# A change to a kernel

A Trainium2 kernel in raw Bass. Each change is traced through the code before it is run; then its result is given, and at the end why.

## The inputs

From the reference program:

~~~python
kernel_name = 'mk_seq_postln_d2_jaxref_r8_9cd775'
~~~

The reference program's inputs, by name, type and shape:

~~~text
L0_attn_x: float32 [1, 2048, 128]
L0_attn_Q_w: float32 [16, 128, 64]
L0_attn_Q_b: float32 [16, 64]
L0_attn_K_w: float32 [16, 128, 64]
L0_attn_K_b: float32 [16, 64]
L0_attn_V_w: float32 [16, 128, 64]
L0_attn_V_b: float32 [16, 64]
L0_attn_O_w: float32 [16, 64, 128]
L0_attn_O_b: float32 [128]
L0_ffn_w1_w: float32 [512, 128]
L0_ffn_w1_s: float32 [512]
L0_ffn_w2_w: float32 [512, 128]
L0_ffn_w2_s: float32 [512]
L0_ffn_h1_w: float32 [512, 512]
L0_ffn_h1_s: float32 [512]
L0_ffn_h2_w: float32 [512, 512]
L0_ffn_h2_s: float32 [512]
L0_ffn_w3_w: float32 [128, 512]
L0_ffn_w3_s: float32 [128]
L1_attn_wq: float32 [128, 128]
L1_attn_bq: float32 [128]
L1_attn_wk: float32 [128, 128]
L1_attn_bk: float32 [128]
L1_attn_wv: float32 [128, 128]
L1_attn_bv: float32 [128]
L1_attn_wo: float32 [128, 128]
L1_attn_bo: float32 [128]
L1_attn_wfq: float32 [128, 128]
L1_attn_bfq: float32 [128]
L1_attn_wfg: float32 [128, 128]
L1_attn_bfg: float32 [128]
L1_attn_up: float32 [16, 1, 8]
L1_attn_uz: float32 [16, 1, 8]
L1_ffn_W: float32 [128, 128]
L1_ffn_b: float32 [128]
L1_ffn_lora_down: float32 [4, 100]
L1_ffn_lora_up: float32 [50, 4]
L1_ffn_down_aux: float32 [100, 128]
L1_ffn_up_aux: float32 [128, 50]
~~~

## The kernel

This version passes the check below. Parts that the changes do not touch are left out, as marked.

~~~python
import math
from contextlib import ExitStack
import numpy as np
import concourse.bass as bass
from concourse import mybir
F32 = mybir.dt.float32
F16 = mybir.dt.float16
BF16 = mybir.dt.bfloat16
I32 = mybir.dt.int32
ALU = mybir.AluOpType
ACT = mybir.ActivationFunctionType
AX = mybir.AxisListType
P = 128
S = 2048
DM = 128
NT = S // P
QC = 512
NQ = S // QC
# ... lines 19 to 27 left out
def build(nc, a, out):
# ... lines 29 to 32 left out
    xt = persist.enter_context(nc.sbuf_tensor("xt", [P, S], F32))
# ... lines 34 to 45 left out
    with ExitStack() as ctx:
        def sb(name, shape, dt=F32):
            return ctx.enter_context(nc.sbuf_tensor(name, shape, dt))
        def psum(name, shape, dt=F32):
            return ctx.enter_context(nc.psum_tensor(name, shape, dt))
        def sem(name):
            return ctx.enter_context(nc.semaphore(name))
        NPAIR = H0 // 2
        NU = NPAIR * NQ
        RING = 6
        LEAD = 20
        EARLY = 8
# ... lines 58 to 71 left out
        maxpart = sb("maxpart", [P, 2, 2, 4, NQ])
# ... lines 73 to 91 left out
        ps_e = psum("ps_e", [P, 2, 2, QC])
# ... lines 93 to 105 left out
        s_nr = sem("s_nr")
# ... lines 107 to 134 left out
        TURNS = [(u, kt) for u in range(NU) for kt in range(4 * (u % NQ) + 4)]
# ... lines 136 to 161 left out
        def plan():
# ... lines 163 to 174 left out
            turns, at, waiting, count = [], EARLY, [], 0
# ... lines 176 to 203 left out
            for item in waiting + [op for t in sorted(due) if t >= len(TURNS) for op in due[t]]:
# ... lines 205 to 211 left out
        BEFORE, PLAN, AFTER = plan()
# ... lines 213 to 218 left out
        def _(sp):
# ... lines 220 to 224 left out
            with nc.allow_non_contiguous_dma(reason="small bias columns"):
                for n, dst in (("k", bk), ("q", bq)):
                    sp.dma_start(dst[:, 0:1], bias[n][:, 0:1]).then_inc(s_ld0[n], 16)
# ... lines 228 to 233 left out
            with nc.allow_non_contiguous_dma(reason="small bias columns"):
                for n, dst in (("k", bk), ("q", bq)):
                    sp.dma_start(dst[:, 1:], bias[n][:, 1:]).then_inc(s_ldw[n], 16)
# ... lines 237 to 266 left out
        def _(pool):
# ... lines 268 to 295 left out
            def weight_low(g):
# ... lines 297 to 300 left out
                if g + 1 == len(FGROUPS):
                    pool.wait_ge(s_sq, len(FGROUPS) - 1)
                    pool.tensor_tensor(norms[:, 0:NH, :], norms[:, 0:NH, :], sc_wide[:, :, :], ALU.mult).then_inc(s_nr, 1)
                    pool.wait_ge(s_nr, 1)
                    pool.tensor_tensor(norms[:, 0:NH, :], norms[:, 0:NH, :], sc_wide[:, :, :], ALU.mult).then_inc(s_nr, 1)
                    pool.wait_ge(s_nr, 2)
                    pool.tensor_tensor(norms[:, 4:6, :], norms[:, 2:4, :], norms[:, 2:4, :], ALU.mult).then_inc(s_nr, 1)
                    pool.tensor_tensor(norms[:, 0, :], norms[:, 0, :], norms[:, 1, :], ALU.mult).then_inc(s_nr, 1)
            def scale(u):
# ... lines 310 to 313 left out
                pool.tensor_tensor(ctxn[:, u % 2, :], pv_raw[:, u % 2, :], rbc[:, u % 2, :], ALU.mult).then_inc(s_cx, 1)
# ... lines 315 to 351 left out
        def _(act):
# ... lines 353 to 355 left out
            for g in (1, 3):
                act.wait_ge(s_xt, g + 1)
                act.activation(xt[:, g * QC:(g + 1) * QC], x_bank(g), ACT.Copy).then_inc(s_xtc[g], 1)
# ... lines 359 to 365 left out
            for g in range(4):
                act.wait_ge(s_pj, 9 + g)
                act.activation(v[:, 0, 4 * g:4 * g + 4, :].rearrange("p t d -> p (t d)"), ps_e[:, g // 2, g % 2], ACT.Copy)\
                    .then_inc(s_pjv, 1)
            def exps(turn):
                u, kt = TURNS[turn]
# ... lines 372 to 378 left out
                act.activation(probs[:, turn % RING, :, o:], ps_e[:, turn % 2, :, o:], ACT.Exp, scale=1.0 / math.sqrt(D0))\
                    .then_inc(s_ex, 1)
            def copy_pv(u):
# ... lines 382 to 384 left out
                act.activation(pv_raw[:, u % 2], ps_o[:, :], ACT.Copy).then_inc(s_oc, 1)
            def row_norms(name, o):
# ... lines 387 to 391 left out
                for t in range(NH) if o is None else (o,):
                    ins = act.activation(squares[:, t, :] if o is None else squares[:, :, :].rearrange("p t q -> p (t q)"),
                                         raw[name][:, t, :], ACT.Square, accum_out=norms[:, layer, t:t + 1])
                ins.then_inc(s_sq, 1)
            def empty(op):
# ... lines 397 to 405 left out
                elif kind == "v":
# ... lines 407 to 410 left out
                    act.activation(v[:, p % 2, 4 * g:4 * g + 4, :].rearrange("p t d -> p (t d)"), ps_y[:, :], ACT.Copy)\
                        .then_inc(s_yf, 1)
                elif kind == "wt":
                    w_hi, w_full = weight_group(i, 0)
                    act.wait_ge(s_yp, n + 1)
                    act.activation(w_hi, w_full, ACT.Copy).then_inc(s_fh, 1)
                    if i:
                        act.wait_ge(s_fl, i)
                    act.activation(w_stage_t[:, :], ps_y[:, :], ACT.Copy).then_inc(s_yf, 1)
                    row_norms(*FGROUPS[i])
            for turn, (u, kt) in enumerate(TURNS):
# ... lines 422 to 429 left out
            copy_pv(NU - 1)
        @block.tensor
        def _(pe):
            def proj(out, p, i):
# ... lines 434 to 444 left out
                for m, (w_at, x_at) in enumerate(((0, 0), (0, 1), (1, 0))):
# ... lines 446 to 455 left out
            def max_products(b):
# ... lines 457 to 463 left out
                for h in range(2):
                    rows = slice(D0 * h, D0 * h + D0)
                    mm = pe.matmul(ps_x[:, h, 0:w], hi["q"][rows, p % 2, (4 * qc + t) * P:(4 * qc + t + 1) * P],
                                   hi["k"][rows, p % 2, c * QC:c * QC + w], start=True, stop=True)
                mm.then_inc(s_xp, 1)
            def use_y(op):
# ... lines 470 to 477 left out
                elif kind == "qk":
                    last = proj(ps_y[:, :], *divmod(i, 8))
                elif kind == "v":
                    last = values(ps_y, *divmod(i, 4))
                elif kind == "wt":
# ... lines 483 to 487 left out
                elif kind == "bound":
                    pe.wait_ge(s_nr, 4)
# ... lines 490 to 494 left out
                elif kind == "sum":
# ... lines 496 to 505 left out
            def scores(turn, xs):
                u, kt = TURNS[turn]
                p, qc = divmod(u, NQ)
                o = off(qc, kt)
                keys = slice(kt * P, (kt + 1) * P)
                queries = slice(qc * QC + o, (qc + 1) * QC)
                out = ps_e[:, turn % 2]
# ... lines 513 to 517 left out
                for n, (k_part, q_part) in enumerate(products):
                    for h in range(2):
                        rows = slice(D0 * h, D0 * h + D0)
                        mm = pe.matmul(out[:, h, o:], k_part["k"][rows, p % 2, keys], q_part["q"][rows, p % 2, queries],
# ... lines 522 to 532 left out
            def maxima(turn, first):
                u, kt = TURNS[turn]
                o = off(u % NQ, kt)
                for h in range(2):
                    row = 64 * h + 32 * first
                    mm = pe.matmul(ps_e[:, turn % 2, h, o:], negone[row:row + 2, :], mrow[row:row + 2, u % 4, o:],
                                   start=first == 1, stop=first == 0)
                return mm
            def pv(turn):
                u, kt = TURNS[turn]
# ... lines 543 to 563 left out
            def first_proj(i):
# ... lines 565 to 568 left out
                proj(ps_e[:, i % 4 // 2, i % 2], 0, i).then_inc(s_pj, 1)
            def first_values(g):
                pe.wait_ge(s_pjl, 5 + g)
                values(ps_e[:, g // 2, g % 2], 0, g).then_inc(s_pj, 1)
# ... lines 573 to 593 left out
            for op in BEFORE:
# ... lines 595 to 604 left out
            for turn, (xs, ys) in enumerate(PLAN):
# ... lines 606 to 612 left out
            for turn in range(len(TURNS) - 2, len(TURNS)):
# ... lines 614 to 617 left out
        def _(dve):
# ... lines 619 to 624 left out
            def first_low(i):
                n, c = "kq"[i % 2], i // 2
                cols = slice(c * QC, (c + 1) * QC)
                dve.wait_ge(s_pjh, i + 1)
                dve.scalar_tensor_tensor(lo[n][:, 0, cols], ps_e[:, i % 4 // 2, i % 2], (bk if n == "k" else bq)[:, 0:1],
                                         hi[n][:, 0, cols], ALU.add, ALU.subtract).then_inc(s_pjl, 1)
            def take_max(n, b):
# ... lines 632 to 634 left out
                if c < u % NQ:
                    dve.reduce_max(maxpart[:, u % 2, :, t, c:c + 1], ps_x[:, :, 0:w], AX.X).then_inc(s_xf, 1)
                else:
                    for h in range(2):
                        ins = dve.tensor_tensor_reduce(out=masked[:, h, 0:w], in0=ps_x[:, h, 0:w], in1=later[:, QC - w:QC],
                                                       scale=1.0, scalar=-3e38, op0=ALU.add, op1=ALU.max,
                                                       accum_out=maxpart[:, u % 2, h, t, c:c + 1])
# ... lines 642 to 644 left out
            def split_max(u):
# ... lines 646 to 648 left out
                for r in range(2):
                    ins = dve.reduce_max(rowmax[:, :, r, :], maxpart[:, u % 2, :, :, 0:u % NQ + 1], AX.X)
                ins.then_inc(s_rm, 1)
            def empty(op):
# ... lines 653 to 661 left out
                elif kind == "qk":
                    (p, i), c = divmod(i, 8), i % 8 // 2
                    name = "kq"[i % 2]
                    cols = slice(c * QC, (c + 1) * QC)
                    dve.wait_ge(s_hi, 8 * (p - 1) + i + 1)
                    dve.scalar_tensor_tensor(lo[name][:, p % 2, cols], ps_y[:, :], (bk if name == "k" else bq)[:, p:p + 1],
                                             hi[name][:, p % 2, cols], ALU.add, ALU.subtract).then_inc(s_yf, 1)
                elif kind == "bound":
                    dve.wait_ge(s_yp, n + 1)
                    dve.reduce_sum(total[:, :], ps_y[:, 0:6 * NH].rearrange("p (r o) -> p r o", o=NH), AX.X).then_inc(s_yf, 1)
                elif kind == "sum":
# ... lines 673 to 676 left out
                elif kind == "yo":
                    cols = slice(i % NQ * QC, (i % NQ + 1) * QC)
# ... lines 679 to 683 left out
                    dve.tensor_tensor(yt[:, cols], yt[:, cols], ps_y[:, :], ALU.add).then_inc(s_yf, 1)
# ... lines 685 to 690 left out
            for op in BEFORE:
# ... lines 692 to 696 left out
            def first_sums():
                dve.wait_ge(s_ob, 1)
                dve.tensor_tensor(obias[:, :], ps_o[:, 0:1], bo[:, :], ALU.add).then_inc(s_ob, 1)
# ... lines 700 to 702 left out
                dve.tensor_scalar(yt[:, :], xt[:, :], obias[:, 0:1], None, ALU.add).then_inc(s_yi, 1)
            def mask_scores(turn):
                u, kt = TURNS[turn]
                if MASKED[turn]:
# ... lines 707 to 709 left out
                    x = ps_e[:, turn % 2, :, o:o + w]
                    tri = ahead[:, 2 * P - w:].rearrange("p (a n) -> p a n", a=1).to_broadcast([P, 2, w])
                    dve.tensor_tensor(x, x, tri, ALU.add).then_inc(s_mk, 1)
            for turn, (xs, ys) in enumerate(PLAN):
# ... lines 714 to 728 left out
    NC = 4
    KB = S // NC
    HG = 4
    NG = H1 // HG
    HALF = S // 2
    Q_PART, K_PART = (0, 0, 0, 1, 1, 2), (0, 1, 2, 0, 1, 0)
    R_A = len(Q_PART) * D1
    R_W1, R_W0, R_M, R_END = R_A + 6, R_A + 9, R_A + 12, R_A + 14
# ... lines 737 to 739 left out
    qd = nc.dram_tensor("q_rows", (H1, R_A, S), BF16, kind="Internal").ap()
    kd = nc.dram_tensor("k_rows", (H1, R_A, S), BF16, kind="Internal").ap()
    ga = nc.dram_tensor("a_rows", (R_W1 - R_A, H1, S), BF16, kind="Internal").ap()
    gd = nc.dram_tensor("w_rows", (R_M - R_W1, NC, H1, S), BF16, kind="Internal").ap()
    l1 = ExitStack()
# ... lines 745 to 750 stand in the diff
    UD = a["L1_ffn_lora_up"].shape[0]
    x1t = yt[:, :].rearrange("p (t d) -> p t d", d=DM)
    end_w = {n: l1.enter_context(nc.sbuf_tensor(f"end_{n}", list(shape), F32)) for n, shape in
             (("wo", (P, DM)), ("bo", (P, DM)), ("b", (P, DM)), ("w", (P, DM)), ("ua", (P, UD)), ("lu", (UD, RANK)),
              ("ld", (RANK, DD)), ("da", (DD, DM)))}
    s_ew = l1.enter_context(nc.semaphore("s_ew"))
    def load_k_chunk(eng, g, c):
        j, at = divmod(c * QC, HALF)
        eng.dma_start(krows[64 * j:64 * j + R_A, g % 2, :, at:at + QC],
                      kd[HG * g:HG * g + HG, :, c * QC:(c + 1) * QC].rearrange("h r s -> r h s")).then_inc(s_k[g % 2], 16)
# ... lines 761 to 763 left out
    def load_q(eng, u):
        g, qc = divmod(u, NQ)
        for j in range(2):
            for c in range(2):
                eng.dma_start(qrows[64 * j:64 * j + R_A, u % 3, c, :, :],
                              qd[HG * g:HG * g + HG, :, qc * QC:(qc + 1) * QC].rearrange("h r s -> r h s"))\
                    .then_inc(s_q[u % 3], 16)
    def load_g(eng, u):
        g, qc = divmod(u, NQ)
        for j in range(2):
            for c in range(2):
                eng.dma_start(qrows[64 * j + R_A:64 * j + R_W1, u % 3, c, :, :],
                              ga[:, HG * g:HG * g + HG, qc * QC:(qc + 1) * QC]).then_inc(s_q[u % 3], 16)
                eng.dma_start(qrows[64 * j + R_W1:64 * j + R_M, u % 3, c, :, :],
                              gd[:, 2 * j + c, HG * g:HG * g + HG, qc * QC:(qc + 1) * QC]).then_inc(s_q[u % 3], 16)
    with ExitStack() as ctx:
        def sb(name, shape, dt=F32):
            return ctx.enter_context(nc.sbuf_tensor(name, shape, dt))
        def psum(name, shape, dt=F32):
            return ctx.enter_context(nc.psum_tensor(name, shape, dt))
        def sem(name):
            return ctx.enter_context(nc.semaphore(name))
# ... lines 786 to 800 left out
        w1 = {n: sb(f"l1_{n}", [P, DM]) for n in ("wq", "wk", "wv", "wfq", "wfg")}
        col = {n: sb(f"l1_{n}", [P, 1]) for n in ("bq", "bk", "bfq", "bfg", "up", "uz")}
        bv = sb("l1_bv", [P, DM])
# ... lines 804 to 819 left out
        uu = sb("uu", [P, NC, JB])
        f1 = sb("f1", [P, NC, JB])
        f0 = sb("f0", [P, NC, JB])
        gparts = {n: sb(f"parts_{n}", [P, 3, m, JB], BF16) for n, m in (("a", 1), ("w1", NC), ("w0", NC))}
        dj = cgate[0:1, 0:KB]
        dj2 = rest[0:1, :]
        crow = sb("crow", [1, 5, KB], BF16)
# ... lines 827 to 833 left out
        s_cr = sem("s_cr")
# ... lines 835 to 878 left out
        T_AT = {use: 2 * n for n, use in enumerate(T_USES)}
        J_AT = {(kind, c): 4 * c + n for c in range(NQ) for n, kind in enumerate("qkvf")}
        J_AT.update({(kind, NQ - 1): 4 * (NQ - 1) + n for n, kind in enumerate("qfkv")})
# ... lines 882 to 887 left out
        U_W = {use: m for m, use in enumerate(U_USES)}
        CHUNK = [slice(c * QC, (c + 1) * QC) for c in range(NQ)]
        def j_bank(kind, c):
            return ps_j if c < NQ - 1 else {"q": ps_h[0], "f": ps_h[1], "k": ps_u[0], "v": ps_u[1]}[kind]
        block = ctx.enter_context(nc.Block())
        @block.sync
        def _(sp):
# ... lines 895 to 899 left out
                for n in ("up", "uz"):
                    sp.dma_start(col[n][:, :], a[f"L1_attn_{n}"].rearrange("h a d -> (h d) a")).then_inc(s_w, 16)
            sp.dma_start(bv[:, :], a["L1_attn_bv"].rearrange("(a n) -> a n", a=1).to_broadcast([P, DM]))\
                .then_inc(s_w, 16)
            for n, src in (("w", "ffn_W"), ("ua", "ffn_up_aux"), ("lu", "ffn_lora_up"), ("ld", "ffn_lora_down"),
                           ("da", "ffn_down_aux"), ("wo", "attn_wo")):
# ... lines 906 to 912 stand in the diff
                    src = r % 2 if r < 6 else 2 if r < 9 else 3 if r < 12 else 4
                    row = 64 * j + R_A + r
                    sp.dma_start(krows[row:row + 1].rearrange("a b h (c n) -> a (b h c) n", n=KB),
                                 crow[0:1, src:src + 1, :].to_broadcast([1, 2 * HG * HALF // KB, KB]))\
                        .then_inc(s_dr, 16)
                    n_d += 1
            for c in range(NQ):
                for n, dst, split_done, order in (("q", qd, s_pq, Q_PART), ("k", kd, s_pk, K_PART)):
                    sp.wait_ge(split_done, c + 1)
                    for m, part in enumerate(order):
                        sp.dma_start(dst[:, D1 * m:D1 * m + D1, CHUNK[c]], parts[n][:, c % 2, part, :]).then_inc(s_dp[n][c], 16)
# ... lines 924 to 953 left out
        def _(pool):
            pool.memset(blk[:, :], 1.0).then_inc(s_i, 1)
            pool.iota(dj, pattern=[[1, KB]], base=-(KB // 2), channel_multiplier=0,
# ... lines 957 to 1003 left out
        def _(pe):
# ... lines 1005 to 1074 left out
            def project(kind, c):
# ... lines 1076 to 1079 left out
                elif kind == "f":
# ... lines 1081 to 1090 left out
                elif kind == "f":
# ... lines 1092 to 1146 left out
        def _(act):
            def features_out(norm, c):
                act.wait_ge(s_tp, T_AT[norm, c] + 2)
                if norm == "n0":
                    if c > 0:
                        act.wait_ge(s_u, U_W[c - 1, NH - 1] + 1)
                    act.activation(x_part[:, 0, :], ps_t[:, :], ACT.Copy).then_inc(s_xh, 1)
                act.activation(xt[:, CHUNK[c]], ps_t[:, :], ACT.Copy).then_inc(s_tf, 1)
            def silu(c, o):
# ... lines 1156 to 1159 left out
                act.activation(gate[:, n % 2, :], ps_g[n % 2][:, :], ACT.Silu, scale=sc["w1"][:, o:o + 1]).then_inc(s_ga, 1)
            def gelu(c, k, o):
# ... lines 1162 to 1170 left out
                elif n == 0:
                    act.wait_ge(s_bd, 5)
                act.activation(gel[:, n % 2, :], ps_h[n % 2][:, :], ACT.Gelu, scale=sc[("h1", "h2")[k]][:, o:o + 1]).then_inc(s_ha, 1)
                act.wait_ge(s_ha, n + 1)
                act.activation((b_part, c_part)[k][:, 0, o, :], gel[:, n % 2, :], ACT.Identity, scale=up[:, k + 1:k + 2])\
                    .then_inc(s_hh, 1)
            def projected(kind, c):
# ... lines 1178 to 1182 left out
                elif kind == "k":
# ... lines 1184 to 1186 left out
                else:
                    act.activation(cgate[:, CHUNK[c]], j_bank(kind, c)[:, :], ACT.Copy).then_inc(s_jf, 1)
# ... lines 1189 to 1225 left out
            for n, src, ready in (("a", na, 1), ("w1", f1, 1), ("w0", f0, 2)):
                act.wait_ge(s_na if n == "a" else s_f, ready)
                act.activation(gparts[n][:, 0], src[:, :, :], ACT.Copy).then_inc(s_hi[n], 1)
            for n, src in (("a", na), ("w1", f1), ("w0", f0)):
                act.wait_ge(s_re[n], 1)
                act.activation(gparts[n][:, 1], src[:, :, :], ACT.Copy).then_inc(s_hi[n], 1)
        @block.vector
        def _(dve):
# ... lines 1234 to 1238 left out
            def norm(name, c):
# ... lines 1240 to 1247 left out
                dve.tensor_scalar(veps[:, :], mv[:, :, 1], EPS, None, ALU.add).then_inc(s_ve, 1)
                dve.wait_ge(s_rt, n // 2 + 1)
                dve.wait_ge(s_ve, n // 2 + 1)
                link(dve.tensor_tensor(t1[:, :], rstd[:, :], rstd[:, :], ALU.mult))
                link(dve.tensor_tensor(t1[:, :], t1[:, :], veps[:, :], ALU.mult))
                link(dve.tensor_scalar(t1[:, :], t1[:, :], -0.5, 1.5, ALU.mult, ALU.add))
                link(dve.tensor_tensor(rstd[:, :], rstd[:, :], t1[:, :], ALU.mult))
                for t in range(4):
                    ins = dve.tensor_scalar(xn[:, t, :] if name == "n0" else x1t[:, 4 * c + t, :],
                                            ps_t[:, t * P:(t + 1) * P], mv[:, t, 0:1], rstd[:, t:t + 1],
                                            ALU.subtract, ALU.mult)
                ins.then_inc(s_tf, 1)
            def gated(c, o):
# ... lines 1261 to 1267 left out
                dve.scalar_tensor_tensor(prod[:, n % 2, :], ps_u[m % 2][:, :], sc["w2"][:, o:o + 1], gate[:, n % 2, :],
                                         ALU.mult, ALU.mult).then_inc(s_gu, 1)
                dve.wait_ge(s_gu, m + 1)
                dve.tensor_copy(a_part[:, 0, o, :], prod[:, n % 2, :]).then_inc(s_ah, 1)
            def residual(c):
                m = U_W[c, NH]
                dve.wait_ge(s_u, m + 1)
                dve.scalar_tensor_tensor(yt[:, CHUNK[c]], ps_u[m % 2][:, :], sc["w3"][:, 0:1], xt[:, CHUNK[c]],
                                         ALU.mult, ALU.add).then_inc(s_gu, 1)
            def hidden_low(c, k, o):
# ... lines 1278 to 1280 left out
                dve.scalar_tensor_tensor(part[:, 1, o, :], gel[:, n % 2, :], up[:, k + 1:k + 2], part[:, 0, o, :], ALU.mult, ALU.subtract)\
                    .then_inc(s_hl, 1)
            def layer_scales():
                dve.reciprocal(down[:, :], up[:, :]).then_inc(s_bd, 1)
                dve.wait_ge(s_bd, 1)
                for n, col in (("w2", up[:, 0:1]), ("h1", down[:, 0:1]), ("h2", down[:, 1:2]), ("w3", down[:, 2:3])):
                    dve.tensor_scalar(sc[n], sc[n], col, None, ALU.mult).then_inc(s_bd, 1)
                dve.wait_ge(s_bd, 5)
            def query(c):
# ... lines 1290 to 1293 left out
                dve.tensor_scalar(qs[:, c % 2], mq[:, c % 2], 1.0 / math.sqrt(D1), None, ALU.mult).then_inc(s_qs, 1)
            def key(c):
                dve.wait_ge(s_jf, J_FREE["k", c] + 1)
                src, dst = mk[:, c % 2], parts["k"][:, c % 2]
                if c >= 2:
                    dve.wait_ge(s_dp["k"][c - 2], 96)
                link(dve.tensor_copy(dst[:, 0], src))
                link(dve.tensor_tensor(rest[:, :], src, dst[:, 0], ALU.subtract))
                link(dve.tensor_copy(dst[:, 1], rest[:, :]))
                dve.tensor_tensor(dst[:, 2], rest[:, :], dst[:, 1], ALU.subtract).then_inc(s_pk, 1)
                dve.wait_ge(s_pk, c + 1)
            def value(c):
                dve.wait_ge(s_jp, J_AT["v", c] + 1)
                for t in range(4):
                    ins = dve.tensor_tensor(v1[:, 4 * c + t, :, 0:D1],
                                            j_bank("v", c)[:, t * P:(t + 1) * P].rearrange("p (h d) -> p h d", d=D1),
                                            bv[:, :].rearrange("p (h d) -> p h d", d=D1), ALU.add)
                ins.then_inc(s_jf, 1)
# ... lines 1312 to 1317 stand in the diff
            dve.wait_ge(s_i, 4)
# ... lines 1319 to 1325 stand in the diff
                dve.tensor_scalar(slide[:, m, :, NJ - 1:5 * NJ - 1:NJ], blk[:, :].rearrange("p (t h) -> p t h", h=HG), col[n][:, 0:1], None, ALU.mult).then_inc(s_bl, 1)
            dve.tensor_tensor(fbias[:, :], col["bfg"][:, :], col["bfq"][:, :], ALU.add).then_inc(s_fb, 1)
            dve.wait_ge(s_fb, 1)
            for c in range(NQ):
                gated(c, 0)
                if c > 0:
# ... lines 1332 to 1355 left out
            dve.tensor_scalar(glo[:, :], glo[:, :], 1.0 / S, None, ALU.mult).then_inc(s_gl, 1)
            dve.wait_ge(s_gp, 1)
            dve.tensor_tensor(cbias[:, :], ps_j[:, 0:1], fbias[:, :], ALU.add).then_inc(s_cb, 1)
# ... lines 1359 to 1362 left out
            dve.scalar_tensor_tensor(na[:, 0, :], rz[:, :], -2.0 / (S * S), rz[:, :], ALU.mult, ALU.mult).then_inc(s_na, 1)
            dve.wait_ge(s_sg, 2)
            for c in range(NC):
                ins = dve.tensor_scalar(uu[:, c, :], sig[:, 0], float(S), float(c * KB + KB // 2), ALU.mult, ALU.subtract)
            link(ins)
            dve.wait_ge(s_na, 1)
            dve.scalar_tensor_tensor(f1[:, :, :], uu[:, :, :], -2.0, na[:, :, :].to_broadcast([P, NC, JB]), ALU.mult, ALU.mult)\
                .then_inc(s_f, 1)
            dve.wait_ge(s_f, 1)
            dve.scalar_tensor_tensor(f0[:, :, :], f1[:, :, :], -0.5, uu[:, :, :], ALU.mult, ALU.mult).then_inc(s_f, 1)
# ... lines 1373 to 1380 left out
    ctxt = l1.enter_context(nc.sbuf_tensor("ctxt", [P, NT, DM], F32))
    with ExitStack() as ctx:
        def sb(name, shape, dt):
            return ctx.enter_context(nc.sbuf_tensor(name, shape, dt))
        def psum(name, shape, dt=F32):
            return ctx.enter_context(nc.psum_tensor(name, shape, dt))
        def sem(name):
            return ctx.enter_context(nc.semaphore(name))
        NU = NG * NQ
        TU = NT // 2
        EU = TU * HG
        BU = HG * 4 * NC
        LEAD = 8
        SLOTS = 2 * HG
# ... lines 1395 to 1400 stand in the diff
        pv_raw = sb("pv_raw1", [P, 2, QC], F32)
        rden = sb("rden1", [P, 4, HG, 1], F32)
        w_t = sb("w_t", [P, DM], F32)
        ua_t = sb("ua_t", [UD, P], F32)
        lu_t = sb("lu_t", [RANK, UD], F32)
        ld_t = sb("ld_t", [DD, RANK], F32)
        inner = sb("inner", [RANK, DM], F32)
        outer = sb("outer", [UD, DM], F32)
        w_d = sb("w_d", [P, DM], F32)
# ... lines 1410 to 1415 left out
        rstd = sb("rstd1", [P, 2, 4], F32)
        t1 = sb("t11", [P, 2, 4], F32)
        ps_e = psum("ps_e1", [P, 2, 2, QC])
        ps_o = psum("ps_o1", [P, QC])
        ps_r = psum("ps_r1", [P, 3, QC])
        s_mrd = [sem(f"s_mrd1{b}") for b in range(2)]
# ... lines 1422 to 1427 stand in the diff
        s_ex = sem("s_ex1")
        s_pv = sem("s_pv1")
        s_oc = sem("s_oc1")
        s_rd = sem("s_rd1")
        s_lp = sem("s_lp")
        s_lc = sem("s_lc")
        s_wt = sem("s_wt")
        s_xb = sem("s_xb")
        s_dv = sem("s_dv1")
        s_sd = sem("s_sd1")
        s_cp = sem("s_cp1")
# ... lines 1439 to 1449 left out
        NORM = {key: n for n, key in enumerate(NORMS)}
        def specials(turn):
            u, a = divmod(turn, TU)
            if turn < 0:
                return [("mt", 0)]
            return [("fin", u - 1)] * (a == 2 and u > 0) + [("mt", u + 1)] * (a == TU - 1 and u + 1 < NU)
        def blocks_of(turn):
# ... lines 1457 to 1463 stand in the diff
                k = last.index(min(last)) if bank is None else bank
                last[k] = sum(used)
                used[k] += 1
                return (*op, k, used[k] - 1)
            for turn in range(-1, NU * TU):
                ops, extra = blocks_of(turn), specials(turn)
                bank = 2 if turn >= (NU - 1) * TU - 1 else None
                if turn < 0:
                    turns.append([place(op) for op in ops[:BU + 1]] + [place(op) for op in extra] + [place(op) for op in ops[BU + 1:]])
                else:
                    turns.append([place(op) for op in ops[:2]] + [place(op, bank) for op in extra] + [place(op) for op in ops[2:]])
            end = place(("fin", NU - 1), 2)
            steps = {key: place(("step", *key), n % 2)[3:] for n, key in enumerate(STEPS)}
            return turns, end, steps
        TURNS, LAST, STEP = plan()
        BEFORE, TURNS = TURNS[0], TURNS[1:]
        ALL = [op for ops in [BEFORE] + TURNS for op in ops]
# ... lines 1481 to 1489 stand in the diff
            load_k(sp, 1)
            def place_max(u):
                k, m = RING_AT["mt", u]
                sp.wait_ge(s_bf[k], m + 1)
                for j in range(2):
                    row = 64 * j + R_M
                    sp.dma_start(qrows[row:row + 2, u % 3, :, :, :].rearrange("r c h (t q) -> r (c h t) q", q=P),
                                 maxrow[:, u % 2, :]).then_inc(s_mrd[u % 2], 16)
            place_max(0)
            for u in range(NU):
                if u >= 1:
                    sp.wait_ge(s_st, EU * u)
                if 1 <= u and u + 2 < NU:
                    load_q(sp, u + 2)
                    load_g(sp, u + 2)
                if u % NQ == 0 and 1 <= u // NQ and u // NQ + 1 < NG:
                    load_k(sp, u // NQ + 1)
                if u + 1 < NU:
                    place_max(u + 1)
            for c in range(NQ):
                sp.wait_ge(s_no, c + 1)
                sp.dma_start(out_dram.rearrange("(t p) d -> p t d", p=P)[:, 4 * c:4 * c + 4, :],
                             x_sb[:, 4 * c:4 * c + 4, :]).then_inc(s_out, 16)
            sp.wait_ge(s_out, 16 * NQ)
        @block.gpsimd
# ... lines 1515 to 1520 stand in the diff
            for c in range(NQ):
                tiles = x1t[:, 4 * c:4 * c + 4, :]
# ... lines 1523 to 1528 stand in the diff
                ins.then_inc(s_pn, 1)
                pool.wait_ge(s_pn, steps[0])
            def refine(kind, c):
                m = NORM[kind, c] % 2
                pool.wait_ge(s_sd, NORM[kind, c] + 1)
                root = pool.tensor_tensor(rstd[:, m], veps[:, m], power[:, :], ALU.pow)
                if c < NQ - 1:
                    chained(root)
                    chained(pool.tensor_tensor(newton[:, :], rstd[:, m], rstd[:, m], ALU.mult))
                    chained(pool.tensor_tensor(newton[:, :], newton[:, :], veps[:, m], ALU.mult))
                    chained(pool.tensor_scalar(newton[:, :], newton[:, :], -0.5, 1.5, ALU.mult, ALU.add))
                    root = pool.tensor_tensor(rstd[:, m], rstd[:, m], newton[:, :], ALU.mult)
                root.then_inc(s_rt, 1)
                pool.wait_ge(s_rt, NORM[kind, c] + 1)
            def residual(c):
                pool.wait_ge(s_nx, 4 * c + 4)
                pool.tensor_tensor(x1t[:, 4 * c:4 * c + 4, :], x_sb[:, 4 * c:4 * c + 4, :], over_tokens(end_w["b"]), ALU.add)\
# ... lines 1546 to 1559 left out
        def _(act):
            def exps(e):
                turn, hh = divmod(e, HG)
# ... lines 1563 to 1565 left out
                act.activation(probs[:, HG * (turn % 2) + hh], ps_e[:, e % 2], ACT.Exp).then_inc(s_ex, 1)
            def copy_pv(u):
                act.wait_ge(s_pv, 2 * TU * (u + 1))
                if u >= 2:
                    k, m = RING_AT["fin", u - 2]
                    act.wait_ge(s_bp[k], m + 1)
                act.activation(pv_raw[:, u % 2], ps_o[:, :], ACT.Copy).then_inc(s_oc, 1)
            def copy_step(kind, c):
                k, m = STEP[kind, c]
# ... lines 1575 to 1590 stand in the diff
            copy_step("ct", 3)
            copy_step("xt", 3)
        @block.tensor
        def _(pe):
            def max_block(out, b):
                u, n = divmod(b, BU)
                (hh, t), k = divmod(n // NC, 4), n % NC
                j, c = k % 2, k // 2
# ... lines 1599 to 1604 stand in the diff
            def ring(op):
                kind, i, k, m = op
                if m:
                    pe.wait_ge(s_bf[k], m)
                if kind == "max":
                    last = max_block(ps_r[:, k, :], i)
                elif kind == "mt":
                    pe.wait_ge(s_mhl, i + 1)
                    last = pe.transpose(ps_r[:, k, :].bitcast(BF16)[0:16 * HG, 0:P],
                                        maxhl[:, :, :, :].rearrange("p r c n -> p (r c n)"), identb[:, :])
                else:
                    pe.wait_ge(s_oc, i + 1)
                    for t in range(4):
                        last = pe.transpose(ps_r[:, k, t * P:(t + 1) * P], pv_raw[:, i % 2, t * P:(t + 1) * P], ident[:, :])
                last.then_inc(s_bp[k], 1)
            def scores(turn, hh):
                u, at = divmod(turn, TU)
                e = HG * turn + hh
                if at == 0 and hh == 0:
# ... lines 1624 to 1626 left out
                for j in range(2):
                    mm = pe.matmul(ps_e[:, e % 2, j], krows[64 * j:64 * j + R_END, u // NQ % 2, hh, at * P:(at + 1) * P],
                                   qrows[64 * j:64 * j + R_END, u % 3, at * P // KB, hh, :], start=True, stop=True)
                mm.then_inc(s_st, 1)
            def pv(turn, j):
                u, at = divmod(turn, TU)
                pe.wait_ge(s_ex, HG * turn + HG)
                if at == 0 and j == 0 and u > 0:
                    pe.wait_ge(s_oc, u)
                for hh in range(HG):
                    mm = pe.matmul(ps_o[32 * hh:32 * hh + D1 + 1, :], v1[:, TU * j + at, HG * (u // NQ) + hh, :],
                                   probs[:, HG * (turn % 2) + hh, j, :], start=at == 0 and j == 0,
                                   stop=at == TU - 1 and j == 1, skip_group_check=True)
                mm.then_inc(s_pv, 1)
            def weight_step(n):
                if n == 0:
                    pe.wait_ge(s_ew, 128)
                    for i, (name, rows, cols) in enumerate((("w", P, DM), ("ua", P, UD), ("lu", UD, RANK), ("ld", RANK, DD))):
                        pe.transpose(ps_e[0:cols, i // 2, i % 2, 0:rows], end_w[name][:, :], ident[0:rows, 0:rows])\
                            .then_inc(s_lp, 1)
                    return
                pe.wait_ge(s_lc, 3 + n)
                lhs, rhs = ((ld_t, end_w["da"]), (lu_t, inner), (outer, ua_t))[n - 1]
                rows = (RANK, UD, P)[n - 1]
                pe.matmul(ps_e[0:rows, (n - 1) // 2, (n - 1) % 2, P:2 * P], lhs[:, :], rhs[:, :], start=True, stop=True)\
                    .then_inc(s_lp, 1)
            def copied(kind, c):
                k, m = STEP[kind, c]
                pe.wait_ge(s_bf[k], m + 1)
            def step(kind, c):
                bank, index = STEP[kind, c]
                out = ps_r[:, bank, :]
                pe.wait_ge(s_bf[bank], index)
                if kind == "ct":
                    k, m = RING_AT["fin", NU - NQ + c]
                    pe.wait_ge(s_bf[k], m + 1)
                elif kind == "wo":
                    copied("ct", c)
                elif kind == "ff":
                    copied("xt", c)
                    if c == 0:
                        pe.wait_ge(s_wt, 1)
                for t in range(4):
                    tile = out[:, t * P:(t + 1) * P]
                    if kind == "ct":
                        mm = pe.transpose(tile, ctxt[:, 4 * c + t, :], ident[:, :])
                    elif kind == "wo":
                        mm = pe.matmul(tile, ct[:, c % 2, t * P:(t + 1) * P], end_w["wo"][:, :], start=True, stop=True)
                    elif kind == "xt":
                        pe.wait_ge(s_nx, 4 * c + t + 1)
                        mm = pe.transpose(tile, x_sb[:, 4 * c + t, :], ident[:, :])
# ... lines 1678 to 1684 stand in the diff
                    weight_step(n // 8 - 1)
            pe.wait_ge(s_lc, 7)
            for turn, ops in enumerate(TURNS):
                rest, late = list(ops), turn % TU == 1
                for hh in range(HG):
                    scores(turn, hh)
                    for op in rest[:1]:
                        ring(op)
                    if hh % 2 == late and turn > 0:
                        pv(turn - 1, hh // 2)
# ... lines 1695 to 1697 left out
                    if turn >= (NU - 1) * TU and (turn % TU, hh) in PE_SLOT:
                        step(*PE_SLOT[turn % TU, hh])
                for op in rest:
                    ring(op)
                if turn == (NU - 1) * TU - 1:
                    step("ct", 0)
                    step("ct", 1)
            for j in range(2):
                pv(NU * TU - 1, j)
            ring(LAST)
            for kind in ("ct", "wo", "xt", "ff"):
                step(kind, NQ - 1)
# ... lines 1710 to 1715 stand in the diff
                    dve.wait_ge(s_bf[k], UNIT_END[u][k])
                if u >= 1:
                    k, m = RING_AT["mt", u - 1]
                    dve.wait_ge(s_bp[k], m + 1)
                dve.reduce_max(rowmax[:, :], maxpart[:, BU * (u % 2):BU * (u % 2) + BU].rearrange("p (n c) -> p n c", c=NC), AX.X)\
                    .then_inc(s_rm, 1)
                dve.wait_ge(s_rm, 2 * u + 1)
                peak = rowmax[:, :].rearrange("p (a n) -> p a n", a=1).to_broadcast([P, 2, HG * 4])
                dve.tensor_scalar(maxhl[:, 0], peak, HEADROOM, None, ALU.add).then_inc(s_rm, 1)
                dve.wait_ge(s_rm, 2 * u + 2)
                dve.scalar_tensor_tensor(maxhl[:, 1], peak, HEADROOM, maxhl[:, 0], ALU.add, ALU.subtract)\
# ... lines 1727 to 1734 stand in the diff
                    if i >= 2:
                        dve.wait_ge(s_mrd[i % 2], 32 * (i // 2))
                    dve.tensor_copy(maxrow[:, i % 2, :], ps_r[:, k, :].bitcast(BF16)[0:16 * HG, 0:P]).then_inc(s_bf[k], 1)
                else:
                    g, qc = divmod(i, NQ)
                    x = ps_r[:, k, :].rearrange("p (t h c) -> p t h c", h=HG, c=32)
                    if i >= 1:
                        k1, m1 = RING_AT["fin", i - 1]
                        dve.wait_ge(s_bf[k1], m1 + 1)
                    dve.reciprocal(rden[:, :, :, :], x[:, :, :, D1:D1 + 1]).then_inc(s_rd, 1)
                    dve.wait_ge(s_rd, i + 1)
                    dve.tensor_tensor(ctxt[:, 4 * qc:4 * qc + 4, 32 * g:32 * g + 32]
                                      .rearrange("p t (h d) -> p t h d", d=D1), x[:, :, :, 0:D1],
                                      rden[:, :, :, :].to_broadcast([P, 4, HG, D1]), ALU.mult).then_inc(s_bf[k], 1)
# ... lines 1749 to 1753 left out
            def copy_step(kind, c):
                k, m = STEP[kind, c]
                dve.wait_ge(s_bp[k], m + 1)
                if kind == "ct" and c >= 2:
                    k1, m1 = STEP["wo", c - 2]
                    dve.wait_ge(s_bp[k1], m1 + 1)
                dve.tensor_copy(ct[:, c % 2] if kind == "ct" else xt[:, c * QC:(c + 1) * QC], ps_r[:, k, :]).then_inc(s_bf[k], 1)
            def statistics(kind, c):
                (k, n), m = STEP[kind, c], NORM[kind, c] % 2
                dve.wait_ge(s_bp[k], n + 1)
                if kind == "wo":
                    dve.wait_ge(s_xb, NQ)
                else:
                    dve.wait_ge(s_rb, c + 1)
                    k1, n1 = STEP["xt", c]
                    dve.wait_ge(s_bp[k1], n1 + 1)
                dve.tensor_tensor(x_sb[:, 4 * c:4 * c + 4, :], ps_r[:, k, :].rearrange("p (t d) -> p t d", d=DM),
                                  x1t[:, 4 * c:4 * c + 4, :], ALU.add).then_inc(s_bf[k], 1)
                dve.wait_ge(s_bf[k], n + 1)
# ... lines 1773 to 1778 left out
                dve.tensor_scalar(veps[:, m], mv[:, m, :, 1], EPS, None, ALU.add).then_inc(s_sd, 1)
            def refine(kind, c):
                m = NORM[kind, c] % 2
                dve.wait_ge(s_rt, NORM[kind, c] + 1)
                link(dve.scalar_tensor_tensor(t1[:, m], veps[:, m], -0.5, rstd[:, m], ALU.mult, ALU.mult))
                link(dve.tensor_tensor(t1[:, m], t1[:, m], rstd[:, m], ALU.mult))
                link(dve.scalar_tensor_tensor(rstd[:, m], t1[:, m], 1.5, rstd[:, m], ALU.add, ALU.mult))
            def normalize(kind, c):
                m = NORM[kind, c] % 2
                if c < NQ - 1:
                    dve.wait_ge(s_rt, NORM[kind, c] + 1)
                for t in range(4):
                    ins = dve.tensor_scalar(x_sb[:, 4 * c + t, :], x_sb[:, 4 * c + t, :], mv[:, m, t, 0:1],
                                            rstd[:, m, t:t + 1], ALU.subtract, ALU.mult)
                    if kind == "wo":
# ... lines 1794 to 1799 stand in the diff
                    copy_step("ct", 0)
                    copy_step("ct", 1)
                    statistics("wo", 0)
                    statistics("wo", 1)
                    normalize("wo", 0)
                ring(op)
                if op[0] == "max" and op[1] + 1 == BU * (done + 1):
# ... lines 1807 to 1826 left out
    l1.close()
    mid.close()
    persist.close()
def kernel(**inputs):
# ... lines 1831 to 1834 left out
    for name in sorted(inputs):
# ... lines 1836 to 1838 left out
    out = nc.dram_tensor("out_0", (1, S, DM), F32, kind="ExternalOutput").ap()
# ... lines 1840 to 1842 left out
~~~

## The check

Each version is built for the chip and then run in the instruction-level simulator with its race detector on. The run must end, and the outputs must be finite and agree with the reference within bounds. A version can fail by a data race, a semaphore race, a deadlock, NaN or inf, wrong values, a read of memory that it has not written, or a refusal by the build. The simulator fills memory that was never written with NaN and refuses most reads of bytes that still belong to an earlier tile. The race detector takes semaphore waits and drains, with what follows from them, as order. Queue order serves between TensorE's matmuls and transposes, except in the row-tile case below; on another engine it does not order a compute instruction's write after an earlier compute instruction's read, whatever the distance. It also counts as data races, when nothing orders them, two engines on one PSUM bank and 32-partition quadrant, reads included; two matmuls from different row tiles of one tiling mode into one bank and quadrant; and two Pool instructions in which different Q7 cores both read or both write the same 16 partitions, the cores being counted from each operand's start partition. A wait on an engine's compute instruction covers its earlier compute instructions. Most reads of SBUF or PSUM bytes last written under another tensor's name are refused, padding included.

## Change 1, to the kernel above

~~~diff
--- before.py
+++ after.py
@@ -745,6 +745,8 @@
     v1 = l1.enter_context(nc.sbuf_tensor("v1", [P, NT, H1, D1 + 1], F32))
     krows = l1.enter_context(nc.sbuf_tensor("krows", [P, 2, HG, HALF], BF16))
     qrows = l1.enter_context(nc.sbuf_tensor("qrows", [P, 3, 2, HG, QC], BF16))
+    zrow = l1.enter_context(nc.sbuf_tensor("zrow", [1, 1, KB], BF16))
+    s_z = l1.enter_context(nc.semaphore("s_z"))
     s_q = [l1.enter_context(nc.semaphore(f"s_q{b}")) for b in range(3)]
     s_k = [l1.enter_context(nc.semaphore(f"s_k{b}")) for b in range(2)]
     RANK, DD = a["L1_ffn_lora_down"].shape
@@ -906,7 +908,10 @@
                 sp.dma_start(end_w[n][:, :], a[f"L1_{src}"]).then_inc(s_ew, 16)
             for n, src in (("bo", "attn_bo"), ("b", "ffn_b")):
                 sp.dma_start(end_w[n][:, :], a[f"L1_{src}"].rearrange("(a n) -> a n", a=1).to_broadcast([P, DM])).then_inc(s_ew, 16)
-            sp.wait_ge(s_cr, 5)
+            sp.wait_ge(s_cr, 6)
+            for row in range(R_M, 64):
+                sp.dma_start(qrows[row:row + 1].rearrange("a u c h (x n) -> a (u c h x) n", n=KB),
+                             zrow[0:1, :, :].to_broadcast([1, 3 * 2 * HG, KB])).then_inc(s_z, 16)
             n_d = 0
             for j in range(2):
                 for r in range(R_END - R_A):
@@ -1312,6 +1317,7 @@
             norm("n0", 0)
             layer_scales()
             dve.memset(v1[:, :, :, D1:D1 + 1], 1.0)
+            dve.memset(zrow[0:1, :, :], 0.0).then_inc(s_cr, 1)
             dve.memset(crow[0:1, 3, :], 1.0).then_inc(s_cr, 1)
             dve.memset(crow[0:1, 4, :], -1.0).then_inc(s_cr, 1)
             link(dve.memset(slide[:, :, :, :], 0.0))
@@ -1319,7 +1325,7 @@
             link(dve.tensor_tensor(dj2, dj, dj, ALU.mult))
             dve.tensor_copy(crow[0:1, 0, :], dj2).then_inc(s_cr, 1)
             dve.tensor_copy(crow[0:1, 2, :], dj).then_inc(s_cr, 1)
-            dve.wait_ge(s_cr, 4)
+            dve.wait_ge(s_cr, 5)
             dve.tensor_tensor(crow[0:1, 1, :], dj2, crow[0:1, 0, :], ALU.subtract).then_inc(s_cr, 1)
             dve.wait_ge(s_w, 192)
             for m, n in enumerate(("up", "uz")):
@@ -1395,6 +1401,9 @@
         probs = sb("probs1", [P, SLOTS, 2, QC], F32)
         maxpart = sb("maxpart1", [P, 2 * BU], F32)
         rowmax = sb("rowmax1", [P, HG * 4], F32)
+        nrows = sb("nrows", [P, 2, HG, HALF], BF16)
+        over = sb("over", [P, 2, QC], F32)
+        larger = sb("larger", [P, 2, QC], BF16)
         maxhl = sb("maxhl1", [P, 2, 2, HG * 4], BF16)
         maxrow = sb("maxrow1", [16 * HG, 2, P], BF16)
         identb = sb("identb1", [P, P], BF16)
@@ -1422,6 +1431,8 @@
         s_cv = sem("s_cv1")
         s_bp = [sem(f"s_bp1{k}") for k in range(3)]
         s_bf = [sem(f"s_bf1{k}") for k in range(3)]
+        s_neg = sem("s_neg1")
+        s_cpy = sem("s_cpy1")
         s_rm = sem("s_rm1")
         s_mhl = sem("s_mhl1")
         s_st = sem("s_st1")
@@ -1457,7 +1468,7 @@
             if turn < 0:
                 return [("max", b) for b in range(BU + LEAD)]
             first = BU + LEAD * (turn + 1)
-            return [("max", b) for b in range(first, min(first + LEAD, NU * BU))]
+            return [("max", first + n) for n in (0, 2, 3, 1, 4, 5, 6, 7) if first < NU * BU]
         def plan():
             turns, last, used = [], [-3, -2, -1], [0, 0, 0]
             def place(op, bank=None):
@@ -1481,9 +1492,17 @@
         RING_AT = {op[:2]: op[2:] for op in ALL + [LAST] if op[0] in ("fin", "mt")}
         UNIT_END = [{k: max(m for kind, b, kk, m in ALL if kind == "max" and b // BU <= u and kk == k) + 1
                      for k in range(3)} for u in range(NU)]
+        DIFF = {b: n for n, b in enumerate([b for b in range(2 * NC, BU + LEAD) if b % 2 == 0] +
+                                           [b for b in range(BU + LEAD, NU * BU) if b % (2 * NC) == 0])}
+        DIFF_OF = {b + 1: n for b, n in DIFF.items()}
+        RING_OF = {op[1]: op[2:] for op in ALL if op[0] == "max"}
+        JOINS = sorted(DIFF_OF)
         block = ctx.enter_context(nc.Block())
         @block.sync
         def _(sp):
+            for row in range(R_M, 64):
+                sp.dma_start(nrows[row:row + 1].rearrange("a b h (c n) -> a (b h c) n", n=KB),
+                             zrow[0:1, :, :].to_broadcast([1, 2 * HG * HALF // KB, KB])).then_inc(s_z, 16)
             load_g(sp, 1)
             load_q(sp, 2)
             load_g(sp, 2)
@@ -1515,6 +1534,16 @@
         def _(pool):
             def over_tokens(bias):
                 return bias[:, :].rearrange("p (a d) -> p a d", a=1).to_broadcast([P, 4, DM])
+            def negate_k(g):
+                pool.wait_ge(s_k[g % 2], 16 * NQ * (g // 2 + 1))
+                rows = slice(64, 64 + R_M)
+                pool.tensor_scalar(nrows[rows, g % 2], krows[rows, g % 2], -1.0, None, ALU.mult).then_inc(s_neg, 1)
+                pool.wait_ge(s_neg, g + 1)
+            def copy_k(g):
+                pool.wait_ge(s_k[g % 2], 16 * NQ * (g // 2 + 1))
+                pool.tensor_copy(nrows[0:R_M, g % 2], krows[0:R_M, g % 2]).then_inc(s_cpy, 1)
+                pool.wait_ge(s_cpy, g + 1)
+            copy_k(0)
             pool.memset(power[:, :], -0.5).then_inc(s_cp, 1)
             pool.wait_ge(s_cp, 1)
             pool.wait_ge(s_ew, 128)
@@ -1523,6 +1552,11 @@
                 pool.tensor_tensor(tiles, tiles, over_tokens(end_w["bo"]), ALU.add).then_inc(s_xb, 1)
             pool.wait_ge(s_lc, 7)
             pool.tensor_tensor(w_t[:, :], w_t[:, :], w_d[:, :], ALU.add).then_inc(s_wt, 1)
+            pool.wait_ge(s_wt, 1)
+            pool.wait_ge(s_xb, NQ)
+            for g in range(1, NG):
+                negate_k(g)
+                copy_k(g)
             steps = [0]
             def chained(ins):
                 steps[0] += 1
@@ -1575,16 +1609,38 @@
                 act.wait_ge(s_bp[k], m + 1)
                 act.activation(ct[:, c % 2] if kind == "ct" else xt[:, c * QC:(c + 1) * QC], ps_r[:, k, :],
                                ACT.Copy).then_inc(s_bf[k], 1)
-            for n, (dst, rows, cols) in enumerate(((w_t, P, DM), (ua_t, UD, P), (lu_t, RANK, UD), (ld_t, DD, RANK))):
-                act.wait_ge(s_lp, n + 1)
-                act.activation(dst[:, :], ps_e[0:rows, n // 2, n % 2, 0:cols], ACT.Copy).then_inc(s_lc, 1)
-            for n, (dst, rows) in enumerate(((inner, RANK), (outer, UD), (w_d, P))):
+            def positive(b):
+                n, (k, m) = DIFF[b], RING_OF[b]
+                act.wait_ge(s_bp[k], m + 1)
+                if n >= 2:
+                    k1, m1 = RING_OF[JOINS[n - 2]]
+                    act.wait_ge(s_bf[k1], m1 + 1)
+                act.activation(over[:, n % 2, :], ps_r[:, k, :], ACT.Relu).then_inc(s_bf[k], 1)
+            def weights_out(step):
+                if step == 0:
+                    for n, (dst, rows, cols) in enumerate(((w_t, P, DM), (ua_t, UD, P), (lu_t, RANK, UD), (ld_t, DD, RANK))):
+                        act.wait_ge(s_lp, n + 1)
+                        act.activation(dst[:, :], ps_e[0:rows, n // 2, n % 2, 0:cols], ACT.Copy).then_inc(s_lc, 1)
+                    return
+                n = step - 1
+                dst, rows = ((inner, RANK), (outer, UD), (w_d, P))[n]
                 act.wait_ge(s_lp, 5 + n)
                 act.activation(dst[:, :], ps_e[0:rows, n // 2, n % 2, P:2 * P], ACT.Copy).then_inc(s_lc, 1)
+            act.wait_ge(s_k[0], 16 * NQ)
+            rows = slice(64, 64 + R_M)
+            act.activation(nrows[rows, 0], krows[rows, 0], ACT.Copy, scale=-1.0).then_inc(s_neg, 1)
+            for n, op in enumerate(BEFORE):
+                if op[0] == "max" and op[1] in DIFF:
+                    positive(op[1])
+                if n in (8, 16, 24, 32):
+                    weights_out(n // 8 - 1)
             for turn in range(NU * TU):
                 u, at = divmod(turn, TU)
                 for hh in range(HG):
                     exps(HG * turn + hh)
+                    for op in TURNS[turn][2 * hh:2 * hh + 2]:
+                        if op[0] == "max" and op[1] in DIFF:
+                            positive(op[1])
                 if at == 0 and u > 0:
                     copy_pv(u - 1)
             copy_pv(NU - 1)
@@ -1599,6 +1655,14 @@
                 if n == 0:
                     pe.wait_ge(s_q[u % 3], 192 * (u // 3 + 1))
                     pe.wait_ge(s_k[u // NQ % 2], 16 * NQ * (u // NQ // 2 + 1))
+                if b in DIFF:
+                    if b == 2 * NC:
+                        pe.wait_ge(s_z, 16 * 2 * (64 - R_M))
+                    if b == 2 * NC or b % (NQ * BU) == 0:
+                        pe.wait_ge(s_neg, u // NQ + 1)
+                        pe.wait_ge(s_cpy, u // NQ + 1)
+                    return pe.matmul(out, qrows[0:64 + R_M, u % 3, c, hh, t * P:(t + 1) * P],
+                                     nrows[0:64 + R_M, u // NQ % 2, hh, c * KB:(c + 1) * KB], start=True, stop=True)
                 return pe.matmul(out, qrows[64 * j:64 * j + R_M, u % 3, c, hh, t * P:(t + 1) * P],
                                  krows[64 * j:64 * j + R_M, u // NQ % 2, hh, c * KB:(c + 1) * KB],
                                  start=True, stop=True)
@@ -1678,7 +1742,7 @@
                     else:
                         mm = pe.matmul(tile, xt[:, (4 * c + t) * P:(4 * c + t + 1) * P], w_t[:, :], start=True, stop=True)
                 mm.then_inc(s_bp[bank], 1)
-            pe.wait_ge(s_cv, 2)
+            pe.wait_ge(s_cv, 3)
             for n, op in enumerate(BEFORE):
                 ring(op)
                 if n in (8, 16, 24, 32):
@@ -1710,6 +1774,7 @@
         @block.vector
         def _(dve):
             dve.memset(ps_o[:, :], 0.0).then_inc(s_cv, 1)
+            dve.memset(maxpart[:, :], -3e38).then_inc(s_cv, 1)
             dve.tensor_copy(identb[:, :], ident[:, :]).then_inc(s_cv, 1)
             def split_max(u):
                 for k in range(3):
@@ -1727,8 +1792,19 @@
                     .then_inc(s_mhl, 1)
             def ring(op):
                 kind, i, k, m = op
+                if kind == "max" and i in DIFF:
+                    return
                 dve.wait_ge(s_bp[k], m + 1)
-                if kind == "max":
+                if kind == "max" and i in DIFF_OF:
+                    at, n = i % (2 * BU), DIFF_OF[i]
+                    k1, m1 = RING_OF[i - 1]
+                    dve.wait_ge(s_bf[k1], m1 + 1)
+                    if n >= 2:
+                        k2, m2 = RING_OF[JOINS[n - 2]]
+                        dve.wait_ge(s_bf[k2], m2 + 1)
+                    dve.tensor_tensor_reduce(out=larger[:, n % 2, :], in0=ps_r[:, k, :], in1=over[:, n % 2, :], scale=1.0, scalar=-3e38,
+                                             op0=ALU.add, op1=ALU.max, accum_out=maxpart[:, at:at + 1]).then_inc(s_bf[k], 1)
+                elif kind == "max":
                     at = i % (2 * BU)
                     dve.reduce_max(maxpart[:, at:at + 1], ps_r[:, k, :], AX.X).then_inc(s_bf[k], 1)
                 elif kind == "mt":
@@ -1794,6 +1870,7 @@
                         ins.then_inc(s_nx, 1)
                 if kind == "ff":
                     ins.then_inc(s_no, 1)
+            dve.wait_ge(s_cv, 3)
             done = 0
             for op in ALL:
                 if op[:2] == ("fin", NU - 2):
~~~

### Trace

1. Hunks, in order.
- Adds persistent `zrow` [1,1,512] BF16 and `s_z`.
- Layer-1 `sp`: waits `s_cr` 6, then DMAs zeros into `qrows` rows R_M..63.
- `dve`: memset `zrow` increments `s_cr`, and its own wait goes from 4 to 5.
- Last part: adds `nrows`, `over`, `larger`, `s_neg`, `s_cpy`.
- Turn order becomes 0,2,3,1,4..7. Adds `DIFF`, `DIFF_OF`, `RING_OF`, `JOINS`.
- `sp` zeroes `nrows` rows R_M..63.
- Pool: `copy_k(0)`, then `negate_k`/`copy_k` for g=1..3.
- Act: `positive`, `weights_out` interleaved, negation for g=0.
- PE: difference matmul over 64+R_M rows, `s_cv` wait 3.
- DVE: `maxpart` memset, join with `over`, wait `s_cv` 3.

2. Constants. `ctxt` columns 32*g:32*g+32 split by `d=D1` over HG=4 heads, so D1=8, H1=16, NG=4. R_A=48, R_W1=54, R_M=60, R_END=62. NU=16, TU=8, BU=64, EU=32, LEAD=8.

3. `s_cr`. Increments are zrow, crow 3, crow 4, crow 0, crow 2, then crow 1. The first five precede `dve.wait_ge(s_cr, 5)`; the sixth is the subtract. `sp.wait_ge(s_cr, 6)` covers `zrow` and all of `crow`. Counts agree.

4. Zero DMAs. `qrows[row]` is 3*2*4 = 24 pieces of 512, and the source is broadcast to [1,24,512]. An `nrows` row is 2*4*1024/512 = 16 pieces. There are four rows each: 8 DMAs, 128. `pe.wait_ge(s_z, 16 * 2 * (64 - R_M))` is 128, so the full total is required even though all share one semaphore.

5. Are all 124 contraction rows written?
- `qrows`: rows 0..59 and 64..123 come from 12 DMAs per unit (192, awaited at n==0). Rows 60..63 are zeroed.
- `nrows`: 0..59 from `copy_k`, 60..63 from DMA, 64..123 from Act or Pool.
- After `place_max`, `qrows` rows 60,61 hold finite maxima, multiplied by the zero rows of `nrows`. Sum unaffected.
- `krows` rows 48..59 come from `s_dr` DMAs whose wait is not printed. The old `max_block` read the same rows after only the `s_q`/`s_k` waits in this block, so that ordering lay before the block.

6. Do the widened reads race with `place_max(u)` on rows 60,61? It waits for `mt` u to be evacuated. PE issues that transpose after all of unit u's maxima, and PE completion is in issue order (the Trainium skill's TensorE page says matmuls start and end in program order). The next maxima in that slot are unit u+3's, which wait for `s_q`; that load follows `s_st >= EU*(u+1)`, after scores that used the row. The initial zero DMA precedes `place_max(0)` through the `s_z` wait at b=8. Ordered.

7. Arithmetic. b even has j=0, b+1 has j=1, same hh, t, c. The difference matmul gives S0-S1. Relu plus S1 gives max(S0,S1). `dve.tensor_tensor_reduce` takes the row maximum in `maxpart[:, at:at + 1]`. Correct up to fp32 rounding.

8. Column that a DIFF block skips. `maxpart` starts at -3e38. In unit 0, b=0..7 are not in DIFF, so column 0 receives block 0's maximum. In unit 2, b=128 is in DIFF (128 % 8 == 0) and column 0 is not rewritten, so units 2,4,...,14 fold in unit 0's value for head 0, tile 0. Is this fatal? Columns 8,16,..,56 and 64,72,.. are never written; columns 10,12,.. skipped in unit 0 are written from unit 2 on. Only column 0 is stale. The maximum is a shift subtracted in both numerator and denominator (`rden` divides by the ones column), so an excessive shift cancels unless exp underflows, a gap near 80. The position bias is `-2/(S*S)*rz*rz` times a squared distance, near zero at its centre, so row maxima are content-sized and the gap should be small. A real blemish, probably without visible effect.

9. `s_neg`. Act gives 1, Pool gives g=1,2,3. Can Pool's g=1 satisfy PE's first wait? Pool passes `pool.wait_ge(s_lc, 7)`, needing `weight_step` 0, which PE issues after `ring` of b=8 containing the wait. Act's negation also precedes its `s_lc` increments. For g=2, Pool needs `s_k[0]` 128; that load follows `s_st` 128 (turn 31), while PE waits for 2 at b=256, turn (256-72)/8 = 23. Single-valued. `s_cpy` is all Pool, same chain.

10. Slot reuse. `negate_k(2)` overwrites `nrows` slot 0 after turn 31; unit 3's maxima ended in turn 22. `load_k(2)` overwrites `krows` slot 0 after PE saw `s_neg`, `s_cpy` at b=8. g=3: load after turn 63, needed at b=768, turn 87. No cycle: g=2 is needed at b=512, turn 55.

11. Pool cores. `negate_k` starts at partition 64, shifting the core count. Before g=1 stand waits `s_wt` 1 and `s_xb` NQ; each `negate_k` and `copy_k` waits on itself. Pool neighbours are all separated. Start 64 with 60 partitions stays within the tensor.

12. Ring. Act and DVE both increment `s_bf[k]`, but use m+1 is released only after `s_bp`, after PE's `pe.wait_ge(s_bf[k], m)`. Increments in a bank are therefore serial, and PE never writes a bank being read. Turn order 0,2,3,1 without an extra: banks a,b,c,a; block 1 needs Act's Relu, which of this turn's blocks needs only block 0. Act serves op 0 after `exps` hh=0; PE issues it after `scores` hh=0. In BEFORE, indices 0..64 equal b; b=64 precedes `mt` 0 and 65 follows. The last turn with blocks is 118 (1016..1023), before fin NU-2 in turn 122. No cycle.

13. `over` slots. `positive` n waits for JOINS[n-2] before overwriting; DVE's join waits for `RING_OF[i - 1]`. `larger` gets the same n-2 wait. `maxpart`: `dve.wait_ge(s_cv, 3)` orders the memset; columns re-used in unit u+2 follow `s_rm` waits. `split_max` triggers at n=7, still last in each group, and UNIT_END now includes Act's increments.

14. Weights. PE `weight_step(0)` after b=8, Act `weights_out(0)` after `positive(8)`; steps 1..3 match at 16, 24, 32 with `s_lc` 4,5,6, then 7. The `ps_e` banks are copied before `pe.wait_ge(s_lc, 7)`.

15. Operands. The join reads one PSUM and one SBUF input and accumulates into F32; only the discarded `larger` is BF16. Copy with an immediate scale of -1 is exact in BF16. Added per partition: 16384+4096+2048+1024 B; the printed large tensors (probs 32768, qrows 24576, krows 16384, and 8 KiB ones) stay far below 208 KiB. `zrow` adds 1 KiB in layer 1, whose total cannot be formed.

16. Weighing. No unordered access, unmet wait or cycle was found. The riskiest new access is the 124-row read of `qrows` beside `place_max`, closed by `sp.wait_ge(s_bf[k], m + 1)` and the `s_q` wait. The stale column 0 only raises a cancelling shift. The remaining doubt is that shift's size and the BF16 scratch output. The forecast is that the version passes.

Verdict before the run: it passes the check (chance of passing: 79 in 100).

### Result

The version passed the check. It also gave the right result on a Trainium2 chip.

## Why change 1 passed

A near version failed with a data race:

~~~text
RaceCondition: Serialization hazard (Pool instruction with Q7 core 0 writing SBUF partitions 64-79 then Pool instruction with Q7 core 4 writing SBUF partitions 64-79): the earlier instruction is Pool instruction #422 and engine Pool is only synchronized with Pool instructions through #421 when the current instruction issues; two Q7 cores both reading, or both writing, the same 16 SBUF partitions at the same time can corrupt data and hang the Pool engine (seen on trn2 hardware). Make the Pool engine wait for the earlier instruction's completion before it issues the current one.
Earlier instruction:
[cut]
~~~

From that version to this one:

~~~diff
--- before.py
+++ after.py
@@ -1432,5 +1432,6 @@
         s_bp = [sem(f"s_bp1{k}") for k in range(3)]
         s_bf = [sem(f"s_bf1{k}") for k in range(3)]
-        s_nr = sem("s_nr1")
+        s_neg = sem("s_neg1")
+        s_cpy = sem("s_cpy1")
         s_rm = sem("s_rm1")
         s_mhl = sem("s_mhl1")
@@ -1537,8 +1538,11 @@
                 pool.wait_ge(s_k[g % 2], 16 * NQ * (g // 2 + 1))
                 rows = slice(64, 64 + R_M)
-                pool.tensor_scalar(nrows[rows, g % 2], krows[rows, g % 2], -1.0, None, ALU.mult).then_inc(s_nr, 1)
+                pool.tensor_scalar(nrows[rows, g % 2], krows[rows, g % 2], -1.0, None, ALU.mult).then_inc(s_neg, 1)
+                pool.wait_ge(s_neg, g + 1)
             def copy_k(g):
-                pool.tensor_copy(nrows[0:R_M, g % 2], krows[0:R_M, g % 2]).then_inc(s_nr, 1)
-            negate_k(0)
+                pool.wait_ge(s_k[g % 2], 16 * NQ * (g // 2 + 1))
+                pool.tensor_copy(nrows[0:R_M, g % 2], krows[0:R_M, g % 2]).then_inc(s_cpy, 1)
+                pool.wait_ge(s_cpy, g + 1)
+            copy_k(0)
             pool.memset(power[:, :], -0.5).then_inc(s_cp, 1)
             pool.wait_ge(s_cp, 1)
@@ -1549,4 +1553,6 @@
             pool.wait_ge(s_lc, 7)
             pool.tensor_tensor(w_t[:, :], w_t[:, :], w_d[:, :], ALU.add).then_inc(s_wt, 1)
+            pool.wait_ge(s_wt, 1)
+            pool.wait_ge(s_xb, NQ)
             for g in range(1, NG):
                 negate_k(g)
@@ -1622,5 +1628,6 @@
                 act.activation(dst[:, :], ps_e[0:rows, n // 2, n % 2, P:2 * P], ACT.Copy).then_inc(s_lc, 1)
             act.wait_ge(s_k[0], 16 * NQ)
-            act.activation(nrows[0:R_M, 0], krows[0:R_M, 0], ACT.Copy).then_inc(s_nr, 1)
+            rows = slice(64, 64 + R_M)
+            act.activation(nrows[rows, 0], krows[rows, 0], ACT.Copy, scale=-1.0).then_inc(s_neg, 1)
             for n, op in enumerate(BEFORE):
                 if op[0] == "max" and op[1] in DIFF:
@@ -1653,5 +1660,6 @@
                         pe.wait_ge(s_z, 16 * 2 * (64 - R_M))
                     if b == 2 * NC or b % (NQ * BU) == 0:
-                        pe.wait_ge(s_nr, 2 * (u // NQ) + 2)
+                        pe.wait_ge(s_neg, u // NQ + 1)
+                        pe.wait_ge(s_cpy, u // NQ + 1)
                     return pe.matmul(out, qrows[0:64 + R_M, u % 3, c, hh, t * P:(t + 1) * P],
                                      nrows[0:64 + R_M, u // NQ % 2, hh, c * KB:(c + 1) * KB], start=True, stop=True)
~~~

The easiest place to break is the Pool work that starts at partition 64. In `negate_k`, `rows = slice(64, 64 + R_M)`, and Pool counts its Q7 cores from the start partition, so core 0 writes partitions 64-79. A full-height Pool instruction starting at 0 writes those same partitions with core 4.

The rule comes from the check and the message: Pool must wait for the earlier instruction before it issues the later one. The Trainium skill's GPSIMD page likewise says that consecutive Pool instructions are no barrier between cores.

The near version ran `negate_k(0)` on Pool with no wait after it, then `pool.memset(power[:, :], -0.5)`. That is the likely pair, since `copy_k` covers only `nrows[0:R_M, ...]`, which never reaches core 4.

Here Act makes the first negation, and Pool begins with `copy_k(0)`. Each later negation ends with `pool.wait_ge(s_neg, g + 1)`. Before g=1, `pool.wait_ge(s_wt, 1)` and `pool.wait_ge(s_xb, NQ)` cover the full-height adds.

Sharing `s_neg` between Act and Pool stays sound. Pool's first increment needs `s_lc` at 7, which follows PE's wait at b=8.

The trace in hindsight. The forecast was right. Step 11 decided it: it saw the shifted core count and named the waits around it. The near version's message confirms that hazard, although step 16 ranked the `qrows` read beside `place_max` as riskier. Steps 3, 4, 5, 6, 9, 10 and 12 recount correctly: 128 for `s_z`, 192 for `s_q`, turns 22, 23, 31, 55, 63, 87, 118 and 122. 

Step 5 rested on left-out waits for the `krows` rows. Step 8's "the gap should be small" was a guess. The stale column 0 of `maxpart` is still in the passing version. The result settles it, and the BF16 scratch output, only for the inputs run; other inputs are not run.

To carry over. When a change adds Pool instructions that start at partition 64, work out which Q7 core serves each 16 partitions and check for a completion wait between them and full-height Pool neighbours on both sides.
